# Wavelet-pooled attention block with a top-2 mixture-of-experts feed-forward layer

A Trainium2 kernel in raw Bass, and a series of changes to it. Each change is traced through the code, then its result is given.

The kernel runs one program per engine, and explicit semaphores are what order the engines against each other. A first phase takes 22 groups of 108 rows through the wavelet matmul, attention, the second normalisation and the top-2 router, with many buffers in two slots picked by `g[1]`; the Pool engine then scatters each row, with its token index and gate, into the DRAM buffer `dispatch`. The Vector engine turns the per-expert counts into the tables `first_i`, which every engine reads to bound its loops, and `origin_i`, from which the sync engine takes its row offsets. A second phase walks tiles of 128 rows numbered through all eight experts: the sync engine loads `xr`, TensorE transposes it and runs both expert layers, ScalarE and VectorE split the values into high and low parts, and Pool adds `y` into `out` by indirect DMA. Several of the second phase's semaphores are seeded with `ONE`, and the waits on them add the same constant.

## The inputs

The reference program's inputs, by name, type and shape:

~~~text
x: float32 [64, 125, 256]
L0_tok_h0: float32 [8]
L0_attn_Wq: float32 [256, 256]
L0_attn_bq: float32 [256]
L0_attn_Wk: float32 [256, 256]
L0_attn_bk: float32 [256]
L0_attn_Wv: float32 [256, 256]
L0_attn_bv: float32 [256]
L0_attn_Wo: float32 [256, 256]
L0_attn_bo: float32 [256]
L0_ffn_w_router: float32 [256, 8]
L0_ffn_w1: float32 [8, 256, 1024]
L0_ffn_b1: float32 [8, 1024]
L0_ffn_w2: float32 [8, 1024, 256]
L0_ffn_b2: float32 [8, 256]
~~~

## The kernel

This version passes the check below. Parts that the changes do not touch are left out, as marked.

~~~python
import concourse.bass as bass
from concourse import mybir
from contextlib import ExitStack
B, N_IN, D = 64, 125, 256
TAPS = 8
N_MID = (N_IN + TAPS - 1) // 2
T = (N_MID + TAPS - 1) // 2
PAD1 = (2 * (N_MID - 1) - N_IN + TAPS) // 2
PAD2 = (2 * (T - 1) - N_MID + TAPS) // 2
HEADS = 16
HD = D // HEADS
NB = 3
P = NB * T
GROUPS = -(-B // NB)
PAIRS = GROUPS // 2
LAST_BATCHES = B - NB * (GROUPS - 1)
QH = 4
QUADS = HEADS // QH
QW = QH * P
VW = HD + 1
KC = D // 128
E, K, HID = 8, 2, 1024
HC = HID // 128
TOKENS = B * T
CAP = int(1.5 * 4 * 512 * K / E)
TILE = 128
REGION = TOKENS + TILE
ROW = D + 2
SPILL = E * REGION
MAXT = TOKENS // TILE
PAD_ROW = GROUPS * P
OUT_ROWS = PAD_ROW + TILE
EPS = 1e-5
FAR = -1e30
def audio_tower(nc, x, h0, wq, bq, wk, bk, wv, bv, wo, bo, w_router, w1, b1, w2, b2, out):
    fp32, f32r, i32, u32 = mybir.dt.float32, mybir.dt.float32r, mybir.dt.int32, mybir.dt.uint32
    ALU = mybir.AluOpType
    ACT = mybir.ActivationFunctionType
    X = mybir.AxisListType.X
    ds = bass.ds
    ctx = ExitStack()
    with ctx:
        def sb(name, shape, dt=fp32):
            return ctx.enter_context(nc.sbuf_tensor(name, shape, dt))
        def sem(name):
            return ctx.enter_context(nc.semaphore(name))
        def wait(eng, semaphore, value):
            if not (isinstance(value, int) and value <= 0):
                eng.wait_ge(semaphore, value)
        passed = sem("passed")
        def stand(eng):
            eng.sem_inc(passed, 1)
        dispatch = nc.dram_tensor("dispatch", (SPILL + K * TILE, ROW), fp32).ap()
# ... lines 54 to 140 left out
        dest = sb("dest", [P, 2, K], i32)
        token = sb("token", [128, 1])
        full = sb("full", [128, E, MAXT])
        ntiles = sb("ntiles", [128, E])
        first = sb("first", [128, E + 1])
        origin = sb("origin", [128, E])
        first_i = sb("first_i", [128, E + 1], i32)
        origin_i = sb("origin_i", [128, E], i32)
        pad_dest = sb("pad_dest", [128, E])
# ... lines 150 to 164 left out
        b1_cur = sb("b1_cur", [128, HC])
        b2_cur = sb("b2_cur", [128, D])
        yb = sb("yb", [128, D])
        y = sb("y", [128, D])
        y_dest = sb("y_dest", [128, 1], i32)
        banks = [ctx.enter_context(nc.psum_tensor(f"bank{i}", [128, 512], fp32)) for i in range(8)]
# ... lines 171 to 191 left out
        lg_mm, top_done, hot_done, rank_mm = sem("lg_mm"), sem("top_done"), sem("hot_done"), sem("rank_mm")
        gexp_done, rank_read, dest_done = sem("gexp_done"), sem("rank_read"), sem("dest_done")
        scattered = [sem("scattered0"), sem("scattered1")]
        tables_done, pads_scattered = sem("tables_done"), sem("pads_scattered")
        w1_split, w2_split = sem("w1_split"), sem("w2_split")
        xr_loaded, xr_mm, meta_taken, xh_done, xs_done = (
            sem("xr_loaded"), sem("xr_mm"), sem("meta_taken"), sem("xh_done"), sem("xs_done"))
        hid_mm, hf_done, hs_done, y_mm, y_read, y_ready, y_added = (
            sem("hid_mm"), sem("hf_done"), sem("hs_done"), sem("y_mm"), sem("y_read"), sem("y_ready"), sem("y_added"))
        y_free = sem("y_free")
        ONE = 1
        act_b1 = sem("act_b1")
        def head(q, i):
            return 8 * (i // 2) + 2 * q + i % 2
        def num(g):
            return 2 * g[0] + g[1]
        def after(g):
            return (g[0], 1) if g[1] == 0 else (g[0] + 1, 0)
        def ahead_of(g):
            return (g[0] - 1, 1) if g[1] == 0 else (g[0], 0)
        def over_groups(eng, step):
            for r in (0, 1):
                step((0, r), r == 1, True)
            with eng.Fori(1, PAIRS - 1) as pair:
                for r in (0, 1):
                    step((pair, r), True, True)
            for r in (0, 1):
                step((PAIRS - 1, r), True, r == 0)
        def is_last(g):
            return isinstance(g[0], int) and num(g) == GROUPS - 1
        def load_table(eng, table, index):
            return eng.value_load(table[0:1, ds(index, 1)] if not isinstance(index, int)
                                  else table[0:1, index:index + 1], min_val=0, max_val=E * REGION)
        block = ctx.enter_context(nc.Block())
        @block.sync
        def _(sp):
            sp.dma_start(h0_bc[:, :], h0.partition_broadcast(128)).then_inc(const_loaded, 16)
            x_v = x.rearrange("b n d -> n b d")
            def load_x(g):
                dst = x_sb[:, g[1], :].rearrange("n (b d) -> n b d", b=NB)
                if is_last(g):
                    sp.dma_start(dst[:, 0:LAST_BATCHES, :], x_v[:, B - LAST_BATCHES:B, :]).then_inc(x_loaded[g[1]], 16)
                    sp.dma_start(dst[:, LAST_BATCHES:NB, :], x_v[:, 0:NB - LAST_BATCHES, :]).then_inc(x_loaded[g[1]], 16)
                else:
                    sp.dma_start(dst, x_v[:, ds(NB * num(g), NB), :]).then_inc(x_loaded[g[1]], 16)
            load_x((0, 0))
            sp.dma_start(wq_sb[:, :, :], wq.rearrange("(c p) n -> p c n", p=128)).then_inc(proj_loaded, 16)
# ... lines 239 to 244 left out
            sp.dma_start(st2[:, :, :], w2[0, :, :].rearrange("(c p) n -> p c n", p=128)).then_inc(stage0_loaded, 16)
            sp.dma_start(b2_bc[:, :, :].rearrange("p e d -> p (e d)"),
                         b2.rearrange("e d -> (e d)").partition_broadcast(128)).then_inc(b2_loaded, 16)
            def store_h2(g):
                sp.wait_ge(h2_done, num(g) + 1)
                sp.dma_start(out[ds(P * num(g), P), :], h2[:, g[1], :]).then_inc(h2_stored[g[1]], 16)
            def step(g, earlier, later):
                if not (isinstance(g[0], int) and num(g) + 2 >= GROUPS):
                    sp.wait_ge(h_mm, num(g) + 1)
                    load_x((g[0] + 1, g[1]))
                if earlier:
                    store_h2(ahead_of(g))
# ... lines 257 to 265 left out
            sp.wait_ge(tables_done, 1)
            for r in (0, 1):
                sp.wait_ge(scattered[r], 16 * K * PAIRS)
            sp.wait_ge(pads_scattered, 16 * E)
            with sp.Fori(0, E) as e:
                origin_e = load_table(sp, origin_i, e)
                first_e = load_table(sp, first_i, e)
                last_e = load_table(sp, first_i, e + 1)
                with sp.Fori(first_e, last_e) as t:
                    sp.wait_ge(xr_mm, ONE + t)
                    sp.wait_ge(meta_taken, ONE + t)
                    row = nc.s_assert_within(
                        origin_e + TILE * t, 0, SPILL - TILE,
                        skip_runtime_bounds_check_because="a region holds every token and a tile of padding")
                    sp.dma_start(xr[:, :], dispatch[ds(row, TILE), :]).then_inc(xr_loaded, 16)
            total = load_table(sp, first_i, E)
            sp.wait_ge(xr_mm, ONE + total)
            sp.wait_ge(meta_taken, ONE + total)
            sp.dma_start(xr[:, :], dispatch[0:TILE, :]).then_inc(xr_loaded, 16)
            sp.wait_ge(y_added, 16 * total)
            stand(sp)
        @block.gpsimd
        def _(pool):
            pool.iota(tap1_i[:, :], pattern=[[1, N_IN]], base=PAD1, channel_multiplier=-2)
            pool.iota(tap2_i[:, :], pattern=[[-2, T]], base=PAD2, channel_multiplier=1).then_inc(iotas_made, 1)
            pool.memset(ident[:, :], 0.0).then_inc(pool_order, 1)
            pool.memset(wave[:, :, :], 0.0).then_inc(masks_made, 1)
# ... lines 293 to 315 left out
            def bias_rows(g):
                n = num(g)
                pool.wait_ge(h_done, n + 1)
                wait(pool, h2_done, n - 1)
                pool.tensor_tensor(hbo[:, g[1], :], h_sb[:, g[1], :], bo_bc[:, :], ALU.add).then_inc(hbo_done, 1)
            def root(g, of, m, v, r, var_ready, ready):
                pool.wait_ge(var_ready, num(g) + 1)
                pool.tensor_tensor(v[:, :], m[:, 1:2], eps[:, :], ALU.add).then_inc(of, 1)
                pool.wait_ge(of, num(g) + 1)
                pool.tensor_tensor(r[:, :], v[:, :], minus_half[:, :], ALU.pow).then_inc(ready, 1)
            var1, var2 = sem("var1"), sem("var2")
            def root1(g):
                root(g, var1, mv, var_eps, rstd, mv_done, rstd_done)
            def root2(g):
                root(g, var2, mv2, var_eps2, rstd2, mv2_done, rstd2_done)
# ... lines 331 to 333 left out
            def split(slot, e):
                if isinstance(e, int) and e == 0:
                    pool.wait_ge(stage0_loaded, 32)
                else:
                    pool.wait_ge(stage_loaded, 32 * e)
                stand(pool)
                pool.tensor_copy(w1h[:, slot, :, :], st1[:, :, :]).then_inc(pool_order, 1)
                pool.tensor_copy(w2h[:, slot, :, :], st2[:, :, :]).then_inc(pool_order, 1)
                pool.wait_ge(pool_order, 3 + 2 * e + 1)
                pool.tensor_tensor(w1l[:, slot, :, :], st1[:, :, :], w1h[:, slot, :, :].bitcast(fp32),
                                   ALU.subtract).then_inc(w1_split, 1)
                pool.wait_ge(pool_order, 3 + 2 * e + 2)
                pool.tensor_tensor(w2l[:, slot, :, :], st2[:, :, :], w2h[:, slot, :, :].bitcast(fp32),
                                   ALU.subtract).then_inc(w2_split, 1)
            def stage(e):
                pool.wait_ge(w1_split, e)
                stand(pool)
                pool.dma_start(st1[:, :, :], w1[ds(e, 1), :, :].rearrange("e (c p) n -> p (e c) n", p=128))\
                    .then_inc(stage_loaded, 16)
                pool.wait_ge(w2_split, e)
                stand(pool)
                pool.dma_start(st2[:, :, :], w2[ds(e, 1), :, :].rearrange("e (c p) n -> p (e c) n", p=128))\
                    .then_inc(stage_loaded, 16)
            split(0, 0)
            stage(1)
            def less_max(g, q):
                n = QUADS * num(g) + q
                pool.wait_ge(mx_done, n + 1)
                wait(pool, pr_done, n - 1)
                pool.tensor_tensor(sm[:, q % 2, :, :], sc[:, q % 2, :, :],
                                   mx[:, q % 2, :].unsqueeze(2).broadcast_to([P, QH, P]), ALU.subtract)\
                    .then_inc(sm_done, 1)
            def second_row(g):
                pool.wait_ge(row0_done, num(g) + 1)
                stand(pool)
                pool.tensor_copy(rows[:, g[1], 1, 0:D], rows[:, g[1], 0, 0:D]).then_inc(row1_done, 1)
            def scatter(g):
                pool.wait_ge(dest_done, num(g) + 1)
                pool.wait_ge(row1_done, num(g) + 1)
                stand(pool)
                for k in range(K):
                    pool.indirect_dma_start(dispatch, bass.IndirectOffsetOnAxis(ap=dest[:, g[1], k:k + 1], axis=0),
                                            rows[:, g[1], k, :], None).then_inc(scattered[g[1]], 16)
            def step(g, earlier, later):
                less_max(g, 0)
                less_max(g, 1)
                less_max(g, 2)
                if earlier:
                    root2(ahead_of(g))
# ... lines 383 to 389 left out
                    scatter(ahead_of(g))
            over_groups(pool, step)
            root2((PAIRS - 1, 1))
            second_row((PAIRS - 1, 1))
            scatter((PAIRS - 1, 1))
            pool.wait_ge(tables_done, 1)
            for e in range(E):
                pool.indirect_dma_start(dispatch, bass.IndirectOffsetOnAxis(ap=pad_dest_i[:, e:e + 1], axis=0),
                                        pad_rows[:, :], None).then_inc(pads_scattered, 16)
            pool.sem_inc(y_free, ONE)
            for r in (0, 1):
                pool.wait_ge(h2_stored[r], 16 * PAIRS)
            def tiles(e):
                first_e = load_table(pool, first_i, e)
                last_e = load_table(pool, first_i, e + 1)
                with pool.Fori(first_e, last_e) as t:
                    pool.wait_ge(y_ready, ONE + t + 1)
                    stand(pool)
                    pool.indirect_dma_start(out, bass.IndirectOffsetOnAxis(ap=y_dest[:, 0:1], axis=0), y[:, :], None,
                                            compute_op=ALU.add).then_inc(y_added, 16)
                    pool.wait_ge(y_added, 16 * t + 16)
                    pool.sem_inc(y_free, 1)
            def split_next(e, slot):
                pool.wait_ge(y_mm, ONE + load_table(pool, first_i, e))
                split(slot, e + 1)
            with pool.Fori(0, E // 2 - 1) as pair:
                for r in (0, 1):
                    e = 2 * pair + r
                    split_next(e, 1 - r)
                    stage(e + 2)
                    tiles(e)
            split_next(E - 2, 1)
            tiles(E - 2)
            tiles(E - 1)
        @block.scalar
        def _(act):
# ... lines 426 to 431 left out
            def h_out(g):
                n = num(g)
                act.wait_ge(h_mm, n + 1)
                wait(act, hbo_done, n - 1)
                wait(act, xn_done, n - 1)
                act.activation(h_sb[:, g[1], :], ps_qk[0:P, 0:D], ACT.Copy).then_inc(h_done, 1)
            def xT_out(g):
                act.wait_ge(xT_mm, num(g) + 1)
                act.activation(xT[:, :, :].rearrange("p c n -> p (c n)"), ps_xv[:, 0:KC * P], ACT.Copy)\
                    .then_inc(xT_done, 1)
            def exp(g, q):
                n = QUADS * num(g) + q
                act.wait_ge(sm_done, n + 1)
                wait(act, prT_mm, n - 1)
                act.activation(pr[:, q % 2, :, :], sm[:, q % 2, :, :], ACT.Exp).then_inc(pr_done, 1)
            def probT_out(g, q):
                n = QUADS * num(g) + q
                act.wait_ge(prT_mm, n + 1)
                wait(act, av_mm, n - 1)
                act.activation(prT[:, q % 2, :, :].rearrange("p h k -> p (h k)"), ps_probT[q % 2][0:P, 0:QW], ACT.Copy)\
                    .then_inc(prT_done, 1)
            def ctxT_out(g):
                act.wait_ge(cxT_mm, num(g) + 1)
                act.activation(cxT[:, :, :].rearrange("p c n -> p (c n)"), ps_tail[:, 0:KC * P], ACT.Copy)\
                    .then_inc(cxT_done, 1)
            def x2T_out(g):
                act.wait_ge(x2T_mm, num(g) + 1)
                act.activation(x2T[:, :, :].rearrange("p c n -> p (c n)"), ps_tail[:, 0:KC * P], ACT.Copy)\
                    .then_inc(x2T_done, 1)
            def gate_exp(g):
                act.wait_ge(top_done, num(g) + 1)
                act.activation(gexp[:, :], top[:, 0:K], ACT.Exp, bias=neg_top[:, 0:1],
                               accum_out=gsum[:, 0:1]).then_inc(gexp_done, 1)
# ... lines 465 to 483 left out
                if earlier:
                    gate_exp(ahead_of(g))
            over_groups(act, step)
            g = (PAIRS - 1, 1)
            ctxT_out(g)
            x2T_out(g)
            gate_exp(g)
            act.wait_ge(tables_done, 1)
            def x_high(n):
                act.wait_ge(xr_mm, ONE + n)
                act.activation(xh[:, :, :].rearrange("p c n -> p (c n)"), ps_xT[:, 0:KC * TILE], ACT.Copy)\
                    .then_inc(xh_done, 1)
            act.sem_inc(hf_done, ONE)
            x_high(1)
            with act.Fori(0, E) as e:
                first_e = load_table(act, first_i, e)
                act.wait_ge(hf_done, ONE + 4 * first_e)
                act.activation(b1_cur[:, :], b1_cols[:, ds(HC * e, HC)], ACT.Copy).then_inc(act_b1, 1)
                act.wait_ge(act_b1, e + 1)
                last_e = load_table(act, first_i, e + 1)
                with act.Fori(first_e, last_e) as t:
                    for b in range(4):
                        act.wait_ge(hid_mm, 4 * t + b + 1)
                        for half in (0, 1):
                            j = 2 * b + half
                            last = act.activation(hf[:, j, :], ps_hidden[b][:, half * TILE:(half + 1) * TILE], ACT.Relu,
                                                  bias=b1_cur[:, j:j + 1])
                        last.then_inc(hf_done, 1)
                    x_high(t + 2)
        @block.vector
        def _(dve):
            done = [0]
            def link(ins):
                done[0] += 1
                ins.then_inc(dve_order, 1)
                dve.wait_ge(dve_order, done[0])
# ... lines 520 to 523 left out
            for tap in range(TAPS):
                for src, hit, level in ((tap1, hit1, level1), (tap2, hit2, level2)):
                    dst = level if tap == 0 else hit
                    last = dve.tensor_scalar(dst[:, :], src[:, :], float(tap), h0_bc[0:N_MID, tap:tap + 1],
                                             ALU.is_equal, ALU.mult)
                link(last)
                if tap:
                    dve.tensor_tensor(level1[:, :], level1[:, :], hit1[:, :], ALU.add)
                    link(dve.tensor_tensor(level2[:, :], level2[:, :], hit2[:, :], ALU.add))
            dve.sem_inc(levels_made, 1)
            dve.wait_ge(iotas_made, 2)
            dve.tensor_copy(rel[:, :], rel_i[:, :])
# ... lines 536 to 540 left out
            link(dve.tensor_copy(odd[:, 1:2], odd_i[:, :]))
            dve.tensor_scalar(odd[:, 0:1], odd[:, 1:2], -1.0, 1.0, ALU.mult, ALU.add)
            root = (2.0 ** 8) ** (1.0 / HEADS)
            for q in range(QUADS):
                for i in range(QH):
                    last = dve.tensor_scalar(score_bias[:, QH * q + i, :], rel[:, :],
                                             1.0 / root ** (head(q, i) + 1), None, ALU.mult)
            last.then_inc(bias_scaled, 1)
            dve.tensor_scalar(region[:, :], experts[:, :], float(REGION), None, ALU.mult)
            dve.tensor_scalar(live[:, :], part[:, :], float(LAST_BATCHES * T), None, ALU.is_lt)
            for k in range(K):
                dve.tensor_scalar(spill[:, k:k + 1], part[:, :], float(SPILL + TILE * k), None, ALU.add)
            dve.wait_ge(masks_made, 3)
            dve.tensor_scalar(pad_rows[:, D:D + 1].bitcast(i32), part[:, :], float(PAD_ROW), None, ALU.add)
            dve.tensor_copy(token[:, :], part[:, :])
            link(dve.memset(count[:, :], 0.0))
            dve.wait_ge(wave_mm, 1)
# ... lines 558 to 561 left out
            link(dve.tensor_copy(vec_cols[:, :], ps_tail[:, 0:E * HC + 2 * KC]))
            dve.sem_inc(setup_done, 1)
            per_group = [0]
            FIRST_STEP, WHOLE = 2, 13
            before_steps = [0]
            def base(g):
                return before_steps[0] + FIRST_STEP - WHOLE + WHOLE * num(g)
            def glink(ins, g):
                per_group[0] += 1
                ins.then_inc(dve_order, 1)
                dve.wait_ge(dve_order, base(g) + per_group[0])
            def moments1(g, at):
                dve.wait_ge(h_done, num(g) + 1)
                glink(dve.bn_stats(stats[:, :], h_sb[:, g[1], :]), at)
                stand(dve)
                dve.bn_aggr(mv[:, :], stats[:, :]).then_inc(mv_done, 1)
            def norm1(g):
                dve.wait_ge(rstd_done, num(g) + 1)
                wait(dve, xT_mm, num(g))
                dve.tensor_scalar(xn[:, :], h_sb[:, g[1], :], mv[:, 0:1], rstd[:, 0:1], ALU.subtract, ALU.mult)\
                    .then_inc(xn_done, 1)
            def qkv_out(g):
# ... lines 584 to 586 left out
                for c in range(KC):
                    dve.tensor_scalar(qT[:, r, c, :], ps_qk[:, c * P:(c + 1) * P], bq_cols[:, c:c + 1], float(HD) ** -0.5,
                                      ALU.add, ALU.mult)
                for c in range(KC):
# ... lines 591 to 595 left out
                dve.tensor_tensor(va[:, r, :, 0:HD], ps_xv[0:P, 0:D].rearrange("p (h d) -> p h d", h=HEADS),
                                  bv_bc[:, :].rearrange("p (h d) -> p h d", h=HEADS), ALU.add).then_inc(v_done, 1)
            def scores(g, q):
                n = QUADS * num(g) + q
                dve.wait_ge(s_mm, n + 1)
                wait(dve, sm_done, n - 1)
                dve.tensor_tensor(sc[:, q % 2, :, :].rearrange("p h k -> p (h k)"), ps_scores[q % 2][0:P, 0:QW],
                                  score_bias[:, QH * q:QH * q + QH, :].rearrange("p h k -> p (h k)"), ALU.add)\
                    .then_inc(sc_done, 1)
                dve.wait_ge(sc_done, n + 1)
                dve.tensor_reduce(mx[:, q % 2, :], sc[:, q % 2, :, :], X, ALU.max).then_inc(mx_done, 1)
            def ctx_out(g):
                n = num(g)
                dve.wait_ge(av_mm, QUADS * n + QUADS)
                cv = ps_ctx[0:P, 0:HEADS * VW].rearrange("p (h v) -> p h v", h=HEADS)
                glink(dve.reciprocal(rden[:, :], cv[:, :, HD]), g)
                wait(dve, cxT_mm, n)
                dve.tensor_tensor(cx[:, :, :], cv[:, :, 0:HD], rden[:, :].unsqueeze(2).broadcast_to([P, HEADS, HD]),
                                  ALU.mult).then_inc(cx_done, 1)
            def moments2(g, at):
                n = num(g)
                r = g[1]
                dve.wait_ge(wo_mm, n + 1)
                dve.wait_ge(hbo_done, n + 1)
                wait(dve, h2_stored[r], 16 * g[0])
                wait(dve, scattered[r], 16 * K * g[0])
                dve.tensor_tensor(h2[:, r, :], ps_tail[0:P, 0:D], hbo[:, r, :], ALU.add).then_inc(h2_done, 1)
                dve.wait_ge(h2_done, n + 1)
                glink(dve.bn_stats(stats2[:, :], h2[:, r, :]), at)
                stand(dve)
                dve.bn_aggr(mv2[:, :], stats2[:, :]).then_inc(mv2_done, 1)
            def norm2(g):
                dve.wait_ge(rstd2_done, num(g) + 1)
                dve.tensor_scalar(rows[:, g[1], 0, 0:D], h2[:, g[1], :], mv2[:, 0:1], rstd2[:, 0:1],
                                  ALU.subtract, ALU.mult).then_inc(row0_done, 1)
            def choose(g, at):
                n = num(g)
                dve.wait_ge(lg_mm, n + 1)
                glink(dve.tensor_copy(lg[:, :], ps_tail[0:P, 256:256 + E]), at)
                stand(dve)
                glink(dve.max(top[:, :], lg[:, :]), at)
                dve.tensor_scalar(neg_top[:, :], top[:, 0:1], -1.0, None, ALU.mult).then_inc(top_done, 1)
                if not (isinstance(g[0], int) and n == 0):
                    dve.tensor_scalar(token[:, :], token[:, :], float(P), None, ALU.add)
                glink(dve.max_index(top_i[:, :], top[:, :], lg[:, :]), at)
                glink(dve.tensor_copy(choice[:, :], top_i[:, 0:K]), at)
                glink(dve.tensor_tensor(hot[:, :, :], experts[0:P, :].unsqueeze(1).broadcast_to([P, K, E]),
                                        choice[:, :].unsqueeze(2).broadcast_to([P, K, E]), ALU.is_equal), at)
                if is_last(g):
                    link_last(dve.tensor_scalar(hot[:, :, :], hot[:, :, :], live[0:P, 0:1], None, ALU.mult))
                dve.tensor_tensor(hot_any[:, :], hot[:, 0, :], hot[:, 1, :], ALU.add).then_inc(hot_done, 1)
            last_links = [0]
            last_order = sem("last_order")
            def link_last(ins):
                last_links[0] += 1
                ins.then_inc(last_order, 1)
                dve.wait_ge(last_order, last_links[0])
            def place(g, at):
                n = num(g)
                r = g[1]
                dve.wait_ge(rank_mm, n + 1)
                glink(dve.tensor_tensor(pos_all[:, :], ps_tail[0:P, 264:264 + E], count[0:P, :], ALU.add), at)
                dve.tensor_tensor(count[:, :], ps_tail[:, 272:272 + E], count[:, :], ALU.add).then_inc(rank_read, 1)
                glink(dve.tensor_tensor(pos_hot[:, :, :], hot[:, :, :], pos_all[:, :].unsqueeze(1).broadcast_to([P, K, E]),
                                        ALU.mult), at)
                glink(dve.tensor_reduce(pos[:, :], pos_hot[:, :, :], X, ALU.add), at)
                dve.wait_ge(gexp_done, n + 1)
                dve.reciprocal(grec[:, :], gsum[:, :])
                dve.tensor_scalar(keep[:, :], pos[:, :], float(CAP), None, ALU.is_lt)
                glink(dve.scalar_tensor_tensor(dest_f[:, :], choice[:, :], float(REGION), pos[:, :], ALU.mult, ALU.add), at)
                if is_last(g):
                    link_last(dve.tensor_scalar(dest_f[:, :], dest_f[:, :], live[0:P, 0:1], None, ALU.mult))
                    link_last(dve.tensor_scalar(keep[:, :], keep[:, :], live[0:P, 0:1], None, ALU.mult))
                    dve.tensor_scalar(neg_top[:, :], live[0:P, :], -1.0, 1.0, ALU.mult, ALU.add)
                    link_last(dve.tensor_scalar(gate[:, :], spill[0:P, :], 1.0, None, ALU.mult))
                    link_last(dve.tensor_scalar(gate[:, :], gate[:, :], neg_top[:, 0:1], None, ALU.mult))
                    link_last(dve.tensor_tensor(dest_f[:, :], dest_f[:, :], gate[:, :], ALU.add))
                dve.tensor_copy(dest[:, r, :], dest_f[:, :])
                glink(dve.tensor_scalar(gate[:, :], gexp[:, :], grec[:, 0:1], None, ALU.mult), at)
                dve.tensor_tensor(rows[:, r, :, D + 1], gate[:, :], keep[:, :], ALU.mult)
                for k in range(K):
                    last = dve.tensor_copy(rows[:, r, k, D:D + 1].bitcast(i32), token[0:P, :])
                last.then_inc(dest_done, 1)
            def norm1_first():
                g = (0, 0)
                dve.wait_ge(h_done, 1)
                link(dve.bn_stats(stats[:, :], h_sb[:, 0, :]))
                dve.bn_aggr(mv[:, :], stats[:, :]).then_inc(mv_done, 1)
                norm1(g)
                qkv_out(g)
            norm1_first()
            before_steps[0] = done[0]
            def step(g, earlier, later):
# ... lines 689 to 708 left out
            over_groups(dve, step)
            g, at = (PAIRS - 1, 1), (PAIRS, 0)
            per_group[0] = -1
            moments2(g, at)
            norm2(g)
            choose(g, at)
            place(g, at)
            done[0] = base(at) + per_group[0]
            dve.wait_ge(rank_read, GROUPS)
            dve.tensor_tensor(pad_dest[:, :], count[:, :], region[:, :], ALU.add)
            link(dve.tensor_tensor(full[:, :, :], count[:, :].unsqueeze(2).broadcast_to([128, E, MAXT]),
                                   steps[:, :].unsqueeze(1).broadcast_to([128, E, MAXT]), ALU.is_gt))
            dve.tensor_scalar(pad_dest_i[:, :], pad_dest[:, :], part[:, 0:1], None, ALU.add)
            link(dve.tensor_reduce(ntiles[:, :], full[:, :, :], X, ALU.add))
            dve.memset(first[:, 0:1], 0.0)
            link(dve.tensor_scalar(ntiles[:, :], ntiles[:, :], 1.0, None, ALU.max))
            for e in range(E):
                link(dve.tensor_tensor(first[:, e + 1:e + 2], first[:, e:e + 1], ntiles[:, e:e + 1], ALU.add))
            dve.tensor_copy(first_i[:, :], first[:, :])
            link(dve.scalar_tensor_tensor(origin[:, :], first[:, 0:E], -float(TILE), region[:, :], ALU.mult, ALU.add))
            link(dve.tensor_copy(origin_i[:, :], origin[:, :]))
            dve.sem_inc(tables_done, 1)
            def x_low(t):
                dve.wait_ge(xr_loaded, 16 * (t + 1))
                dve.tensor_copy(meta_next[:, :], xr[:, D:ROW]).then_inc(meta_taken, 1)
                dve.wait_ge(xh_done, t + 1)
                dve.tensor_tensor(xl[:, :, :].rearrange("p c n -> p (c n)"), ps_xT[:, 0:KC * TILE],
                                  xh[:, :, :].bitcast(fp32).rearrange("p c n -> p (c n)"), ALU.subtract).then_inc(xs_done, 1)
            hid_high, out_biased = sem("hid_high"), sem("out_biased")
            for s in (meta_taken, y_read, y_ready):
                dve.sem_inc(s, ONE)
            x_low(0)
            dve.wait_ge(b2_loaded, 16)
            with dve.Fori(0, E) as e:
                first_e = load_table(dve, first_i, e)
                dve.wait_ge(y_read, ONE + first_e)
                dve.tensor_copy(b2_cur[:, :], b2_bc[:, ds(e, 1), :].rearrange("p e d -> p (e d)"))
                last_e = load_table(dve, first_i, e + 1)
                with dve.Fori(first_e, last_e) as t:
                    dve.wait_ge(y_ready, ONE + t)
                    dve.wait_ge(meta_taken, ONE + t + 1)
                    dve.tensor_copy(meta[:, :], meta_next[:, :])
                    for b in range(4):
                        dve.wait_ge(hf_done, ONE + 4 * t + b + 1)
                        dve.tensor_copy(hh[:, 2 * b:2 * b + 2, :], hf[:, 2 * b:2 * b + 2, :]).then_inc(hid_high, 1)
                        dve.wait_ge(hid_high, 4 * t + b + 1)
                        dve.tensor_tensor(hl[:, 2 * b:2 * b + 2, :], hf[:, 2 * b:2 * b + 2, :],
                                          hh[:, 2 * b:2 * b + 2, :].bitcast(fp32), ALU.subtract).then_inc(hs_done, 1)
                    x_low(t + 1)
                    dve.wait_ge(y_mm, ONE + t + 1)
                    dve.tensor_tensor(yb[:, :], ps_y[:, 0:D], b2_cur[:, :], ALU.add).then_inc(y_read, 1)
                    dve.wait_ge(y_free, ONE + t)
                    dve.wait_ge(y_read, ONE + t + 1)
                    dve.tensor_copy(y_dest[:, :], meta[:, 0:1].bitcast(i32))
                    dve.tensor_scalar(y[:, :], yb[:, :], meta[:, 1:2], None, ALU.mult).then_inc(y_ready, 1)
        @block.tensor
        def _(pe):
            def transposes(dst, src, rows_, cols):
                for c in range(KC):
                    last = pe.transpose(dst[:, c * cols:(c + 1) * cols], src[:, c * 128:(c + 1) * 128],
                                        ident[0:rows_, 0:rows_])
                return last
# ... lines 771 to 777 left out
            def wavelet(g):
                r = g[1]
                pe.wait_ge(x_loaded[r], 16 * g[0] + (32 if is_last(g) else 16))
                wait(pe, qk_done, num(g))
                for b in range(NB):
                    last = pe.matmul(ps_qk[0:P, 0:D], wave[:, b, :], x_sb[:, r, b * D:(b + 1) * D],
                                     start=(b == 0), stop=(b == NB - 1))
                last.then_inc(h_mm, 1)
            def norm_T(g):
                pe.wait_ge(xn_done, num(g) + 1)
                wait(pe, v_done, num(g))
                transposes(ps_xv, xn, P, P).then_inc(xT_mm, 1)
            def qkv(g):
                pe.wait_ge(xT_done, num(g) + 1)
                for i, w in enumerate((wq_sb, wk_sb)):
                    for m in range(KC):
                        for c in range(KC):
                            last = pe.matmul(ps_qk[:, (KC * i + m) * P:(KC * i + m + 1) * P],
                                             w[:, c, m * 128:(m + 1) * 128], xT[:, c, :], start=(c == 0), stop=(c == KC - 1))
                last.then_inc(qk_mm, 1)
                for c in range(KC):
                    last = pe.matmul(ps_xv[0:P, 0:D], xT[:, c, :], wv_sb[:, c, :], start=(c == 0), stop=(c == KC - 1))
                last.then_inc(v_mm, 1)
            def scores(g, q):
                n = QUADS * num(g) + q
                if q == 0:
                    pe.wait_ge(qk_done, num(g) + 1)
                wait(pe, sc_done, n - 1)
                at = slice(32 * q, 32 * q + 32)
                for i in range(QH):
                    c, odd_head = i // 2, i % 2
                    last = pe.matmul(ps_scores[q % 2][0:P, i * P:(i + 1) * P], qT[at, g[1], c, :],
                                     kT[at, g[1], odd_head, c, :], start=True, stop=True)
                last.then_inc(s_mm, 1)
            def prob_T(g, q):
                n = QUADS * num(g) + q
                pe.wait_ge(pr_done, n + 1)
                wait(pe, prT_done, n - 1)
                for i in range(QH):
                    last = pe.transpose(ps_probT[q % 2][0:P, i * P:(i + 1) * P], pr[:, q % 2, i, :], ident[0:P, 0:P])
                last.then_inc(prT_mm, 1)
            def values(g, q):
                n = QUADS * num(g) + q
                pe.wait_ge(prT_done, n + 1)
                if q == 0:
                    pe.wait_ge(v_done, num(g) + 1)
                    wait(pe, cx_done, num(g))
                for i in range(QH):
                    h = head(q, i)
                    last = pe.matmul(ps_ctx[0:P, h * VW:(h + 1) * VW], prT[:, q % 2, i, :], va[:, g[1], h, :],
                                     start=True, stop=True)
                last.then_inc(av_mm, 1)
            def ctx_T(g):
                pe.wait_ge(cx_done, num(g) + 1)
                wait(pe, rank_read, num(g))
                transposes(ps_tail, cx[:, :, :].rearrange("p h d -> p (h d)"), P, P).then_inc(cxT_mm, 1)
            def project(g):
                pe.wait_ge(cxT_done, num(g) + 1)
                for c in range(KC):
                    last = pe.matmul(ps_tail[0:P, 0:D], cxT[:, c, :], wo_sb[:, c, :], start=(c == 0), stop=(c == KC - 1))
                last.then_inc(wo_mm, 1)
            def norm2_T(g):
                pe.wait_ge(row0_done, num(g) + 1)
                transposes(ps_tail, rows[:, g[1], 0, :], P, P).then_inc(x2T_mm, 1)
            def route(g):
                pe.wait_ge(x2T_done, num(g) + 1)
                for c in range(KC):
                    last = pe.matmul(ps_tail[0:P, 256:256 + E], x2T[:, c, :], wr_sb[:, c, :], start=(c == 0), stop=(c == KC - 1))
                last.then_inc(lg_mm, 1)
            def rank(g):
                pe.wait_ge(hot_done, num(g) + 1)
                pe.matmul(ps_tail[0:P, 264:264 + E], before[:, :], hot_any[:, :], start=True, stop=True)
                pe.matmul(ps_tail[:, 272:272 + E], ones[:, :], hot_any[:, :], start=True, stop=True).then_inc(rank_mm, 1)
# ... lines 851 to 887 left out
            ctx_T(g)
            project(g)
            norm2_T(g)
            route(g)
            rank(g)
            pe.wait_ge(tables_done, 1)
            def row_T(n):
                pe.wait_ge(xr_loaded, 16 * n)
                transposes(ps_xT, xr, TILE, TILE).then_inc(xr_mm, 1)
            for s in (xr_mm, y_mm):
                pe.sem_inc(s, ONE)
            row_T(1)
            with pe.Fori(0, E // 2) as pair:
                for slot in (0, 1):
                    e = 2 * pair + slot
                    pe.wait_ge(w1_split, e + 1)
                    pe.wait_ge(w2_split, e + 1)
                    stand(pe)
                    first_e = load_table(pe, first_i, e)
                    last_e = load_table(pe, first_i, e + 1)
                    with pe.Fori(first_e, last_e) as t:
                        pe.wait_ge(xs_done, t + 1)
                        for b in range(4):
                            for half in (0, 1):
                                j = 2 * b + half
                                js = slice(j * 128, (j + 1) * 128)
                                terms = [(w, v, c) for c in range(KC)
                                         for w, v in ((w1h, xh), (w1h, xl), (w1l, xh))]
                                for i, (w, v, c) in enumerate(terms):
                                    last = pe.matmul(ps_hidden[b][:, half * TILE:(half + 1) * TILE], w[:, slot, c, js],
                                                     v[:, c, :], start=(i == 0), stop=(i == len(terms) - 1))
                            last.then_inc(hid_mm, 1)
                        row_T(t + 2)
                        pe.wait_ge(y_read, ONE + t)
                        for j in range(HC):
                            if j % 2 == 0:
                                pe.wait_ge(hs_done, 4 * t + j // 2 + 1)
                            for i, (v, w) in enumerate(((hh, w2h), (hh, w2l), (hl, w2h))):
                                last = pe.matmul(ps_y[:, 0:D], v[:, j, :], w[:, slot, j, :],
                                                 start=(j == 0 and i == 0), stop=(j == HC - 1 and i == 2))
                        last.then_inc(y_mm, 1)
_INS = ['x', 'L0_tok_h0', 'L0_attn_Wq', 'L0_attn_bq', 'L0_attn_Wk', 'L0_attn_bk', 'L0_attn_Wv', 'L0_attn_bv',
        'L0_attn_Wo', 'L0_attn_bo', 'L0_ffn_w_router', 'L0_ffn_w1', 'L0_ffn_b1', 'L0_ffn_w2', 'L0_ffn_b2']
def kernel(**inputs):
# ... lines 932 to 937 left out
    for name in _INS:
        a = _np.ascontiguousarray(inputs[name])
        arrays[f"in_{name}"] = a
        args.append(nc.dram_tensor(f"in_{name}", a.shape, _mybir.dt.from_np(a.dtype), kind="ExternalInput").ap())
    args.append(nc.dram_tensor("out_rows", (OUT_ROWS, D), _mybir.dt.float32, kind="ExternalOutput").ap())
# ... lines 943 to 946 left out
~~~

## The check

Each version is built for the chip and then run in the instruction-level simulator with its race detector on. The run must end, and the outputs must be finite and agree with the reference within bounds. A version can fail by a data race (a PSUM bank conflict among them), a semaphore race, a deadlock, NaN or inf, wrong values, a read of memory that it has not written, or a refusal by the build. The simulator fills memory that was never written with NaN and refuses most reads of bytes that still belong to an earlier tile.

## Change 1, to the kernel above

~~~diff
--- before.py
+++ after.py
@@ -272,15 +272,15 @@
                 first_e = load_table(sp, first_i, e)
                 last_e = load_table(sp, first_i, e + 1)
                 with sp.Fori(first_e, last_e) as t:
-                    sp.wait_ge(xr_mm, ONE + t)
-                    sp.wait_ge(meta_taken, ONE + t)
+                    sp.wait_ge(xr_mm, t)
+                    sp.wait_ge(meta_taken, t)
                     row = nc.s_assert_within(
                         origin_e + TILE * t, 0, SPILL - TILE,
                         skip_runtime_bounds_check_because="a region holds every token and a tile of padding")
                     sp.dma_start(xr[:, :], dispatch[ds(row, TILE), :]).then_inc(xr_loaded, 16)
             total = load_table(sp, first_i, E)
-            sp.wait_ge(xr_mm, ONE + total)
-            sp.wait_ge(meta_taken, ONE + total)
+            sp.wait_ge(xr_mm, total)
+            sp.wait_ge(meta_taken, total)
             sp.dma_start(xr[:, :], dispatch[0:TILE, :]).then_inc(xr_loaded, 16)
             sp.wait_ge(y_added, 16 * total)
             stand(sp)
~~~

The change drops `ONE` from the sync engine's four waits on `xr_mm` and `meta_taken`, and leaves the seeding of both semaphores as it was. Two things are to be checked: whether `xr_mm` at `t` shows that `row_T` has finished reading the previous tile from `xr`, and whether `meta_taken` at `t` shows that `x_low` has copied that tile's `xr[:, D:ROW]` into `meta_next`.

TensorE runs `pe.sem_inc(s, ONE)` on `xr_mm` before `row_T(1)`, so the count is 1 before any transpose and 1 + n after `row_T(n)`. DMA t overwrites the tile that `row_T(t)` transposes, and the count showing that transpose done is 1 + t. `sp.wait_ge(xr_mm, t)` asks for one less; at t = 1 the seed alone meets it.

`meta_taken` is seeded to 1 by `dve.sem_inc(s, ONE)`, and `x_low(0)` raises it to 2. `sp.wait_ge(meta_taken, t)` at t = 1 is likewise met by the seed, with nothing copied into `meta_next` yet.

So the sync engine issues `sp.dma_start(xr[:, :], dispatch[ds(row, TILE), :])` for t = 0 and then again for t = 1; `ntiles` is at least 1 for each of eight experts, so t = 1 exists. The first load's 16 on `xr_loaded` is awaited in `row_T(1)` and `x_low(0)`, and the lowered bounds require neither. The Trainium skill's DMA page states that one queue does not order the writes of two DMAs. Both loads write `xr` unordered.

Verdict: it fails with a data race.

Result: the version failed with a data race.

~~~text
RaceCondition: Single-core race (core 0)
WRITE(xr) without proper synchronization with prior op WRITE(xr) that updates xr_loaded to 16, but this WRITE only waited on xr_loaded >= 0. Both are SDMA packets (numbered per (queue, engine) ring, over the whole run, in the order their producers registered them): prior is packets on HWDGE queue of SP (qSPDynamicHW) engines 0,1,2,3,4,5,6,7,8,9,10,11,12,13,14,15 (#54 on engine 0); current is packets on HWDGE queue of SP (qSPDynamicHW) engines 0,1,2,3,4,5,6,7,8,9,10,11,12,13,14,15 (#55 on engine 0): same ring (engine 0), but no packet from #54 up to (not including) #55 carries DMB or WB, and a  [cut]
[cut]
~~~

## Change 2, to the kernel above

~~~diff
--- before.py
+++ after.py
@@ -745,20 +745,20 @@
                 dve.tensor_copy(b2_cur[:, :], b2_bc[:, ds(e, 1), :].rearrange("p e d -> p (e d)"))
                 last_e = load_table(dve, first_i, e + 1)
                 with dve.Fori(first_e, last_e) as t:
-                    dve.wait_ge(y_ready, ONE + t)
-                    dve.wait_ge(meta_taken, ONE + t + 1)
+                    dve.wait_ge(y_ready, t)
+                    dve.wait_ge(meta_taken, t + 1)
                     dve.tensor_copy(meta[:, :], meta_next[:, :])
                     for b in range(4):
-                        dve.wait_ge(hf_done, ONE + 4 * t + b + 1)
+                        dve.wait_ge(hf_done, 4 * t + b + 1)
                         dve.tensor_copy(hh[:, 2 * b:2 * b + 2, :], hf[:, 2 * b:2 * b + 2, :]).then_inc(hid_high, 1)
                         dve.wait_ge(hid_high, 4 * t + b + 1)
                         dve.tensor_tensor(hl[:, 2 * b:2 * b + 2, :], hf[:, 2 * b:2 * b + 2, :],
                                           hh[:, 2 * b:2 * b + 2, :].bitcast(fp32), ALU.subtract).then_inc(hs_done, 1)
                     x_low(t + 1)
-                    dve.wait_ge(y_mm, ONE + t + 1)
+                    dve.wait_ge(y_mm, t + 1)
                     dve.tensor_tensor(yb[:, :], ps_y[:, 0:D], b2_cur[:, :], ALU.add).then_inc(y_read, 1)
-                    dve.wait_ge(y_free, ONE + t)
-                    dve.wait_ge(y_read, ONE + t + 1)
+                    dve.wait_ge(y_added, 16 * t)
+                    dve.wait_ge(y_read, t + 1)
                     dve.tensor_copy(y_dest[:, :], meta[:, 0:1].bitcast(i32))
                     dve.tensor_scalar(y[:, :], yb[:, :], meta[:, 1:2], None, ALU.mult).then_inc(y_ready, 1)
         @block.tensor
~~~

The change drops `ONE` from the waits in the vector engine's tile loop and replaces its wait on `y_free` by one on `y_added`, with the seeding left in place. Two things are to be checked: whether `y_mm` at `t + 1` shows that tile `t`'s sum in `ps_y` is complete, and whether `hf_done` at `4 * t + b + 1` shows that block `b` of `hf` is written.

TensorE seeds `y_mm` to 1 through `pe.sem_inc(s, ONE)`, and tile t's last matmul brings it to t + 2. `dve.wait_ge(y_mm, t + 1)` at t = 0 is met by the seed, so the `yb` addition could read `ps_y` before its sum is complete. `dve.wait_ge(y_read, t + 1)` is short in the same way. Both stand after the block loop.

ScalarE runs `act.sem_inc(hf_done, ONE)` before its tile loop, and each block's second `Relu` adds 1. Block b of tile t is therefore written at 4 * t + b + 2. The new bound at t = 0, b = 0 is 1, which the seed gives.

The Vector engine then reads `hf[:, 0:2, :]` for `hh`. Meanwhile TensorE still has 12 matmuls for that block after `xs_done`, and ScalarE two `Relu` activations after `hid_mm`. The lowered `meta_taken` bound is also met by its seed, but `x_low(0)` had written `meta_next`, so that read does not find unwritten memory. Block 0 of `hf` has never been written, so its read finds unwritten memory, ahead of the `y_mm` and `y_read` faults.

Verdict: it reads memory that it has not written, or goes out of bounds.

Result: the version read memory that it had not written, or went out of bounds.

~~~text
RuntimeError: Attempt to read data for sbuf tensor hf (id: 111) accessed memory that's uninitialized
~~~

## Change 3, to the kernel above

~~~diff
--- before.py
+++ after.py
@@ -198,8 +198,6 @@
             sem("xr_loaded"), sem("xr_mm"), sem("meta_taken"), sem("xh_done"), sem("xs_done"))
         hid_mm, hf_done, hs_done, y_mm, y_read, y_ready, y_added = (
             sem("hid_mm"), sem("hf_done"), sem("hs_done"), sem("y_mm"), sem("y_read"), sem("y_ready"), sem("y_added"))
-        y_free = sem("y_free")
-        ONE = 1
         act_b1 = sem("act_b1")
         def head(q, i):
             return 8 * (i // 2) + 2 * q + i % 2
@@ -272,15 +270,15 @@
                 first_e = load_table(sp, first_i, e)
                 last_e = load_table(sp, first_i, e + 1)
                 with sp.Fori(first_e, last_e) as t:
-                    sp.wait_ge(xr_mm, ONE + t)
-                    sp.wait_ge(meta_taken, ONE + t)
+                    sp.wait_ge(xr_mm, t)
+                    sp.wait_ge(meta_taken, t)
                     row = nc.s_assert_within(
                         origin_e + TILE * t, 0, SPILL - TILE,
                         skip_runtime_bounds_check_because="a region holds every token and a tile of padding")
                     sp.dma_start(xr[:, :], dispatch[ds(row, TILE), :]).then_inc(xr_loaded, 16)
             total = load_table(sp, first_i, E)
-            sp.wait_ge(xr_mm, ONE + total)
-            sp.wait_ge(meta_taken, ONE + total)
+            sp.wait_ge(xr_mm, total)
+            sp.wait_ge(meta_taken, total)
             sp.dma_start(xr[:, :], dispatch[0:TILE, :]).then_inc(xr_loaded, 16)
             sp.wait_ge(y_added, 16 * total)
             stand(sp)
@@ -396,21 +394,18 @@
             for e in range(E):
                 pool.indirect_dma_start(dispatch, bass.IndirectOffsetOnAxis(ap=pad_dest_i[:, e:e + 1], axis=0),
                                         pad_rows[:, :], None).then_inc(pads_scattered, 16)
-            pool.sem_inc(y_free, ONE)
             for r in (0, 1):
                 pool.wait_ge(h2_stored[r], 16 * PAIRS)
             def tiles(e):
                 first_e = load_table(pool, first_i, e)
                 last_e = load_table(pool, first_i, e + 1)
                 with pool.Fori(first_e, last_e) as t:
-                    pool.wait_ge(y_ready, ONE + t + 1)
+                    pool.wait_ge(y_ready, t + 1)
                     stand(pool)
                     pool.indirect_dma_start(out, bass.IndirectOffsetOnAxis(ap=y_dest[:, 0:1], axis=0), y[:, :], None,
                                             compute_op=ALU.add).then_inc(y_added, 16)
-                    pool.wait_ge(y_added, 16 * t + 16)
-                    pool.sem_inc(y_free, 1)
             def split_next(e, slot):
-                pool.wait_ge(y_mm, ONE + load_table(pool, first_i, e))
+                pool.wait_ge(y_mm, load_table(pool, first_i, e))
                 split(slot, e + 1)
             with pool.Fori(0, E // 2 - 1) as pair:
                 for r in (0, 1):
@@ -490,14 +485,13 @@
             gate_exp(g)
             act.wait_ge(tables_done, 1)
             def x_high(n):
-                act.wait_ge(xr_mm, ONE + n)
+                act.wait_ge(xr_mm, n)
                 act.activation(xh[:, :, :].rearrange("p c n -> p (c n)"), ps_xT[:, 0:KC * TILE], ACT.Copy)\
                     .then_inc(xh_done, 1)
-            act.sem_inc(hf_done, ONE)
             x_high(1)
             with act.Fori(0, E) as e:
                 first_e = load_table(act, first_i, e)
-                act.wait_ge(hf_done, ONE + 4 * first_e)
+                act.wait_ge(hf_done, 4 * first_e)
                 act.activation(b1_cur[:, :], b1_cols[:, ds(HC * e, HC)], ACT.Copy).then_inc(act_b1, 1)
                 act.wait_ge(act_b1, e + 1)
                 last_e = load_table(act, first_i, e + 1)
@@ -735,30 +729,28 @@
                 dve.tensor_tensor(xl[:, :, :].rearrange("p c n -> p (c n)"), ps_xT[:, 0:KC * TILE],
                                   xh[:, :, :].bitcast(fp32).rearrange("p c n -> p (c n)"), ALU.subtract).then_inc(xs_done, 1)
             hid_high, out_biased = sem("hid_high"), sem("out_biased")
-            for s in (meta_taken, y_read, y_ready):
-                dve.sem_inc(s, ONE)
             x_low(0)
             dve.wait_ge(b2_loaded, 16)
             with dve.Fori(0, E) as e:
                 first_e = load_table(dve, first_i, e)
-                dve.wait_ge(y_read, ONE + first_e)
+                dve.wait_ge(y_read, first_e)
                 dve.tensor_copy(b2_cur[:, :], b2_bc[:, ds(e, 1), :].rearrange("p e d -> p (e d)"))
                 last_e = load_table(dve, first_i, e + 1)
                 with dve.Fori(first_e, last_e) as t:
-                    dve.wait_ge(y_ready, ONE + t)
-                    dve.wait_ge(meta_taken, ONE + t + 1)
+                    dve.wait_ge(y_ready, t)
+                    dve.wait_ge(meta_taken, t + 1)
                     dve.tensor_copy(meta[:, :], meta_next[:, :])
                     for b in range(4):
-                        dve.wait_ge(hf_done, ONE + 4 * t + b + 1)
+                        dve.wait_ge(hf_done, 4 * t + b + 1)
                         dve.tensor_copy(hh[:, 2 * b:2 * b + 2, :], hf[:, 2 * b:2 * b + 2, :]).then_inc(hid_high, 1)
                         dve.wait_ge(hid_high, 4 * t + b + 1)
                         dve.tensor_tensor(hl[:, 2 * b:2 * b + 2, :], hf[:, 2 * b:2 * b + 2, :],
                                           hh[:, 2 * b:2 * b + 2, :].bitcast(fp32), ALU.subtract).then_inc(hs_done, 1)
                     x_low(t + 1)
-                    dve.wait_ge(y_mm, ONE + t + 1)
+                    dve.wait_ge(y_mm, t + 1)
                     dve.tensor_tensor(yb[:, :], ps_y[:, 0:D], b2_cur[:, :], ALU.add).then_inc(y_read, 1)
-                    dve.wait_ge(y_free, ONE + t)
-                    dve.wait_ge(y_read, ONE + t + 1)
+                    dve.wait_ge(y_added, 16 * t)
+                    dve.wait_ge(y_read, t + 1)
                     dve.tensor_copy(y_dest[:, :], meta[:, 0:1].bitcast(i32))
                     dve.tensor_scalar(y[:, :], yb[:, :], meta[:, 1:2], None, ALU.mult).then_inc(y_ready, 1)
         @block.tensor
@@ -894,8 +886,6 @@
             def row_T(n):
                 pe.wait_ge(xr_loaded, 16 * n)
                 transposes(ps_xT, xr, TILE, TILE).then_inc(xr_mm, 1)
-            for s in (xr_mm, y_mm):
-                pe.sem_inc(s, ONE)
             row_T(1)
             with pe.Fori(0, E // 2) as pair:
                 for slot in (0, 1):
@@ -918,7 +908,7 @@
                                                      v[:, c, :], start=(i == 0), stop=(i == len(terms) - 1))
                             last.then_inc(hid_mm, 1)
                         row_T(t + 2)
-                        pe.wait_ge(y_read, ONE + t)
+                        pe.wait_ge(y_read, t)
                         for j in range(HC):
                             if j % 2 == 0:
                                 pe.wait_ge(hs_done, 4 * t + j // 2 + 1)
~~~

The change removes `ONE`, the seeding increments and `y_free`, and makes the vector engine wait on `y_added` before it rewrites `y_dest` and `y`. Two things are to be checked: whether `y_added` at `16 * t` keeps `y`, `y_dest` and successive accumulations into `out` apart, and whether every unseeded wait names a count its producers reach at the right moment, zero bounds included.

`dve.wait_ge(y_added, 16 * t)` stands before tile t's writes of `y_dest` and `y`. Pool issues accumulation t after `pool.wait_ge(y_ready, t + 1)`, which the `y` scaling of tile t reaches, and each accumulation adds 16. At 16 * t accumulations 0 to t - 1 have landed and none is in flight. The rewrite touches nothing still being read, and accumulation t starts on a settled `out`.

`row_T(n)` leaves `xr_mm` at n and `x_low(t)` leaves `meta_taken` at t + 1, so the sync engine's bound t means tile t - 1 is transposed and its metadata copied. `hf_done` gains 4 per tile: 4 * t + b + 1 is block b of tile t, and `4 * first_e` covers all earlier experts. `y_mm`, `y_read` and `y_ready` gain 1 per tile, so t + 1 names tile t, while t and `first_e` name the tiles before.

Bounds of 0 pass at once, where `xr`, `ps_y`, `meta`, `b1_cur`, `b2_cur` and weight slot 1 have no earlier tile to protect. Each bound names work that can finish without the waiter's next step.

Verdict: it passes the check.

Result: the version passed the check.

## Change 4, to the kernel above

~~~diff
--- before.py
+++ after.py
@@ -741,7 +741,7 @@
             dve.wait_ge(b2_loaded, 16)
             with dve.Fori(0, E) as e:
                 first_e = load_table(dve, first_i, e)
-                dve.wait_ge(y_read, ONE + first_e)
+                dve.wait_ge(y_read, first_e)
                 dve.tensor_copy(b2_cur[:, :], b2_bc[:, ds(e, 1), :].rearrange("p e d -> p (e d)"))
                 last_e = load_table(dve, first_i, e + 1)
                 with dve.Fori(first_e, last_e) as t:
~~~

The change lowers by `ONE` the vector engine's wait on `y_read` ahead of the `b2_cur` copy, with the seeding of `y_read` left in place. Two things are to be checked: whether the previous expert's last `yb` addition has finished reading `b2_cur` before the copy rewrites it, and whether the copy is complete before the new expert's first `yb` addition reads `b2_cur`.

`y_read` is seeded to 1 and each `yb` addition adds 1, so the previous expert's last tile, t = first_e - 1, leaves it at 1 + first_e. The new bound, `first_e`, is one addition short of that. Inside that last tile, however, the Vector engine passes `dve.wait_ge(y_read, ONE + t + 1)`, which there is 1 + first_e, before its `y_dest` copy. The `b2_cur` copy comes later in the same program, so that addition has ended. For expert 0 no addition comes before, and `dve.wait_ge(b2_loaded, 16)` covers the source.

Between the `b2_cur` copy and the first `yb` addition the Vector engine issues the `meta` copy, four `hh` copies, four `hl` subtractions and two instructions in `x_low`: eleven in all. Each `dve.wait_ge(hid_high, 4 * t + b + 1)` waits for completion of an `hh` copy issued after the `b2_cur` copy. The Trainium skill's PSUM page calls the VectorE queue strict FIFO, so the bias copy is finished by then, as in the kernel before the change. The addition reads the new expert's bias.

Verdict: it passes the check.

Result: the version passed the check.
